# A change to a kernel

A Trainium2 kernel in Tile. Each change is traced through the code before it is run; then its result is given, and at the end why.

## The inputs

The reference program's inputs, by name, type and shape:

~~~text
x: float32 [32, 128, 512]
cond_1024: float32 [32, 512]
L0_cond_ln_g: float32 [512]
L0_cond_ln_b: float32 [512]
L0_cond_Wg: float32 [512, 512]
L0_cond_bg: float32 [512]
L0_cond_Wb: float32 [512, 512]
L0_cond_bb: float32 [512]
L0_cond_Wqkv: float32 [1536, 512]
L0_cond_bqkv: float32 [1536]
L0_cond_Wp: float32 [512, 512]
L0_cond_bp: float32 [512]
L0_cond_W1: float32 [2048, 512]
L0_cond_b1: float32 [2048]
L0_cond_W2: float32 [512, 2048]
L0_cond_b2: float32 [512]
L1_cond_norm1_w: float32 [512]
L1_cond_film1_w: float32 [512, 1024]
L1_cond_film1_b: float32 [1024]
L1_cond_q_w: float32 [512, 512]
L1_cond_q_b: float32 [512]
L1_cond_k_w: float32 [512, 512]
L1_cond_k_b: float32 [512]
L1_cond_v_w: float32 [512, 512]
L1_cond_v_b: float32 [512]
L1_cond_proj_w: float32 [512, 512]
L1_cond_proj_b: float32 [512]
L1_cond_norm2_w: float32 [512]
L1_cond_film2_w: float32 [512, 1024]
L1_cond_film2_b: float32 [1024]
L1_cond_mlp_w1: float32 [512, 2048]
L1_cond_mlp_b1: float32 [2048]
L1_cond_mlp_w2: float32 [2048, 512]
L1_cond_mlp_b2: float32 [512]
~~~

## The kernel

This version passes the check below.

~~~python
from contextlib import ExitStack
import concourse.bass as bass
import concourse.tile as tile
from concourse import mybir
from concourse.bass import ts
from concourse.masks import make_identity
from concourse._compat import with_exitstack
FP = mybir.dt.float32
FR = mybir.dt.float32r
AF = mybir.ActivationFunctionType
ALU = mybir.AluOpType
AX = mybir.AxisListType
B, N, D = 32, 128, 512
P = 128
KC = D // P
HEADS, HD = 16, 32
F = 4 * D
FC = F // P
G = 4
NG = B // G
EPS_LN = 1e-5
EPS_RMS = 1e-6
ISD = float(D) ** -0.5
C_BQ0, C_BK0, C_BV0, C_BK1, C_BV1, C_B1 = range(0, 24, 4)
NCOLS = C_B1 + FC
(R_BG, R_LNG, R_LNB, R_BB, R_SC1, R_SH1, R_N1, R_SC2, R_SH2, R_N2,
 R_BP0, R_BP1, R_B2, R_BQ1) = range(14)
PARTS = ((0, 0), (0, 1), (1, 0))
@with_exitstack
def cond_seq_kernel(ctx: ExitStack, tc, x, condT, wcond, w0, w1, wk1, wm1, wm2, cols, rows, out):
    nc = tc.nc
    ctx.enter_context(nc.allow_non_contiguous_dma(reason="broadcast rows"))
    const = ctx.enter_context(tc.tile_pool(name="const", bufs=1))
    big = ctx.enter_context(tc.tile_pool(name="big", bufs=19))
    dp = ctx.enter_context(tc.tile_pool(name="dp", bufs=6))
    pp = ctx.enter_context(tc.tile_pool(name="pp", bufs=8))
    lp = ctx.enter_context(tc.tile_pool(name="lp", bufs=7))
    sm = ctx.enter_context(tc.tile_pool(name="sm", bufs=4))
    dram = ctx.enter_context(tc.tile_pool(name="dram", bufs=1, space=bass.MemoryType.DRAM))
    ps_mm = ctx.enter_context(tc.tile_pool(name="ps_mm", bufs=2, space=bass.MemoryType.PSUM))
    ps_s = ctx.enter_context(tc.tile_pool(name="ps_s", bufs=2, space=bass.MemoryType.PSUM))
    ps_e = ctx.enter_context(tc.tile_pool(name="ps_e", bufs=4, space=bass.MemoryType.PSUM))
    def mm_tile(name):
        return ps_mm.tile([P, D], FP, tag="mm", name=name)
    def s_tile(name):
        return ps_s.tile([P, D], FP, tag="s", name=name)
    def e_bank(name):
        return ps_e.tile([P, D], FP, tag="e", name=name)
    def w_tile(name, dt=FR, shape=(P, KC, D)):
        return big.tile(list(shape), dt, tag="w", name=name)
    def d_tile(name, dt=FR, shape=(P, 2, D)):
        return dp.tile(list(shape), dt, tag="d", name=name)
    def p_tile(name, dt=FP, shape=(P, D)):
        return pp.tile(list(shape), dt, tag="p", name=name)
    def l_tile(name, dt=FP, shape=(P, D)):
        return lp.tile(list(shape), dt, tag="l", name=name)
    def r_tile(name):
        return const.tile([P, D], FP, tag="row", bufs=3, name=name)
    def chunks(t, n=KC):
        return t.rearrange("p (c f) -> p c f", c=n)
    def load(t, src, by=None):
        (by or nc.sync).dma_start(out=t, in_=src)
        return t
    def row_of(r, n=P, make=p_tile):
        t = make(f"row{r}")
        load(t[:n], rows[r].partition_broadcast(n))
        return t
    ident = const.tile([P, P], FP, name="ident")
    make_identity(nc, ident)
    nc.scalar.preload_act_table_set("natural_log_exp_and_others")
    neghalf = const.tile([P, 1], FP, name="neghalf")
    nc.gpsimd.memset(neghalf, -0.5)
    ones = const.tile([P, P], FP, name="ones")
    nc.gpsimd.memset(ones, 1.0)
    col = load(const.tile([P, NCOLS], FP, name="col"), cols)
    cT = load(const.tile([P, KC, B], FP, name="cT"), condT)
    pick = const.tile([P, G, P], FR, name="pick")
    rootd = const.tile([P, HD], FP, name="rootd")
    nc.vector.memset(rootd, float(D) ** 0.5)
    nmx = [const.tile([P, 4, 32], FP, name=f"nmx{j}") for j in range(2)]
    for t in nmx:
        nc.gpsimd.memset(t, 0.0)
    def split_sb(pair, sl, src, eng=None):
        hi, lo = (t[sl] for t in pair)
        nc.vector.tensor_copy(hi, src)
        (eng or nc.gpsimd).tensor_tensor(lo, src, hi.bitcast(FP), ALU.subtract)
    def split_ps(pair, sl, ps):
        hi, lo = (t[sl] for t in pair)
        nc.scalar.copy(hi, ps)
        nc.vector.tensor_tensor(lo, ps, hi.bitcast(FP), ALU.subtract)
    def w_pair(name):
        return w_tile(f"{name}h"), w_tile(f"{name}l")
    def d_pair(name):
        t = d_tile(name)
        return t[:, 0], t[:, 1]
    def load_split(name, src):
        pair = w_pair(name)
        for k in range(KC):
            st = load(p_tile(f"{name}s{k}"), src[:, k])
            split_sb(pair, (slice(None), k), st, nc.vector if k % 2 else nc.gpsimd)
        return pair
    def split_w(pair, raw, k, eng):
        hi, lo = (t[:, k] for t in pair)
        nc.scalar.copy(hi, raw[:, k])
        eng.tensor_tensor(lo, raw[:, k], hi.bitcast(FP), ALU.subtract)
    def sub(pair, *sl):
        return tuple(t[(slice(None), *sl)] for t in pair)
    def mm3(make, terms, done=None):
        calls = [(a[pa], b[pb]) for a, b in terms for pa, pb in PARTS]
        n = len(calls)
        st = {}
        def call(j):
            if j == 0:
                st["ps"] = make()
            nc.tensor.matmul(st["ps"], *calls[j], start=(j == 0), stop=(j == n - 1))
            if j == n - 1 and done:
                done(st["ps"])
        return [lambda j=j: call(j) for j in range(n)]
    def blocks(stream, n):
        def block(j):
            for call in stream[j : j + n]:
                call()
        return [lambda j=j: block(j) for j in range(0, len(stream), n)]
    def run(*streams):
        order = sorted(
            ((j + 0.5) / len(s), i, j) for i, s in enumerate(streams) for j in range(len(s))
        )
        for _, i, j in order:
            streams[i][j]()
    mod = [dram.tile([B, 2, D], FP, name=f"mod{j}") for j in range(2)]
    def cond_l0(wc, rows4, sel4):
        ps, psg = mm_tile("psc"), mm_tile("pscg")
        for q in (0, 96):
            nc.tensor.matmul(ps[q : q + B], sel4[:, q : q + 32], rows4, start=True, stop=False)
        nc.tensor.matmul(psg[:64], sel4[:, 32:96], rows4, start=True, stop=True)
        lng, lnb, a, b = (p_tile(f"c{nm}")[:B] for nm in ("lng", "lnb", "a", "b"))
        nc.scalar.copy(lng, psg[:B])
        nc.scalar.copy(lnb, psg[32 : 32 + B])
        yield
        for k in range(KC):
            for j, q in enumerate((0, 96)):
                nc.tensor.matmul(
                    ps[q : q + B], cT[:, k, :], wc[k // 2][:, 2 * j + k % 2],
                    start=False, stop=(k == KC - 1),
                )
        nc.scalar.copy(b, ps[96 : 96 + B])
        pairs = d_tile("cs")
        def parts(j, t):
            nc.sync.dma_start(out=mod[0][:, j], in_=t)
            nc.vector.tensor_copy(pairs[:B, j], t)
            nc.vector.tensor_tensor(
                pairs[32 : 32 + B, j], t, pairs[:B, j].bitcast(FP), ALU.subtract
            )
        nc.vector.tensor_tensor(a, ps[:B], lng, ALU.mult)
        parts(0, a)
        yield [pairs[: 2 * B, 0]]
        nc.vector.tensor_tensor(lnb, ps[:B], lnb, ALU.mult)
        nc.vector.tensor_tensor(b, b, lnb, ALU.add)
        parts(1, b)
        yield [pairs[: 2 * B, 1]]
    def cond_w(j):
        return load(w_tile(f"wc{j}", FP), wcond[:, j])
    def cond_layer(i, r_sc, r_sh, r_n):
        ws = [cond_w(2 + 2 * i + j) for j in range(2)]
        a = p_tile(f"ca{i}")
        for j, r in enumerate((r_sc, r_sh)):
            load(a[32 * j : 32 * j + 32], rows[r].partition_broadcast(32))
        n = row_of(r_n, B)[:B]
        def work():
            ps = mm_tile(f"psc{i}")
            for k in range(KC):
                for j in range(2):
                    nc.tensor.matmul(
                        ps[32 * j : 32 * j + 32], cT[:, k, :], ws[j][:, k],
                        start=(k == 0), stop=(k == KC - 1),
                    )
            nc.vector.tensor_tensor(a[: 2 * B], ps[: 2 * B], a[: 2 * B], ALU.add)
            nc.vector.scalar_tensor_tensor(a[:B], a[:B], 1.0, n, ALU.add, ALU.mult)
            if i == 1:
                turning.append(a)
                return
            for j in range(2):
                nc.sync.dma_start(out=mod[1 + i][:, j], in_=a[32 * j : 32 * j + 32])
        return work
    mod2d = dram.tile([P, KC, 2 * B], FP, name="mod2d")
    turning = []
    def cond_turn():
        (a,) = turning
        ps, t = s_tile("pscT"), p_tile("caT")
        for c in range(KC):
            nc.tensor.transpose(
                ps[:, ts(c, 2 * B)], a[: 2 * B, ts(c, P)], ident[: 2 * B, : 2 * B]
            )
        n = 2 * B * KC
        nc.scalar.copy(t[:, :n], ps[:, :n])
        nc.sync.dma_start(out=mod2d.rearrange("p c b -> p (c b)"), in_=t[:, :n])
    def mod_rows(layer, b):
        t = d_tile(f"mod{layer}_{b}", FP)
        load(
            t.rearrange("p a d -> p (a d)"),
            mod[layer][b].rearrange("a d -> (a d)").partition_broadcast(P),
        )
        return t[:, 0], t[:, 1]
    xs = [[x[ts(b, P), :] for b in range(B)]]
    for n in range(2):
        xs.append([dram.tile([P, D], FP, name=f"xs{n}_{b}") for b in range(B)])
    def load_x(layer, b, tag="x"):
        return load(l_tile(f"{tag}{layer}_{b}"), xs[layer][b])
    def stats_of(name, t, kind):
        st = sm.tile([P, 6], FP, tag="st", name=f"st{name}")
        nc.vector.bn_stats(st, t)
        mv = sm.tile([P, 2], FP, tag="mv", name=f"mv{name}")
        nc.vector.bn_aggr(mv, st)
        v = sm.tile([P, 1], FP, tag="v", name=f"v{name}")
        if kind == "ln":
            nc.vector.tensor_scalar(v, mv[:, 1:2], EPS_LN, None, ALU.add)
        else:
            nc.vector.scalar_tensor_tensor(
                v, mv[:, 0:1], mv[:, 0:1], mv[:, 1:2], ALU.mult, ALU.add
            )
            nc.vector.tensor_scalar(v, v, EPS_RMS, None, ALU.add)
        r = sm.tile([P, 1], FP, tag="r", name=f"r{name}")
        nc.gpsimd.tensor_tensor(r, v, neghalf, ALU.pow)
        return mv[:, 0:1], r
    hs = {}
    def spread(name, parts, b, sel):
        ps = mm_tile(name)
        nc.tensor.matmul(ps, sel[:, b], parts, start=True, stop=True)
        return ps
    class Prep:
        def __init__(self, layer, b, X=None, modulation=None):
            self.layer, self.b, self.name = layer, b, f"n{layer}_{b}"
            self.X = load_x(layer, b) if X is None else X
            self.sc, self.sh = modulation or mod_rows(layer, b)
            if layer == 1 and b % G == 0:
                us1[b // G] = sm.tile([P, G], FP, tag="us", name=f"us{self.name}")
        def stats(self):
            self.m, self.r = stats_of(self.name, self.X, "rms" if self.layer else "ln")
        def first(self):
            self.stats()
            self.scaled()
        def scaled(self):
            m = self.m
            self.h = p_tile(f"h{self.name}")
            if self.layer == 0:
                nc.vector.scalar_tensor_tensor(
                    self.h, self.X, m, self.sc, ALU.subtract, ALU.mult
                )
        def second(self):
            h, r = self.h, self.r
            if self.layer == 0:
                nc.vector.scalar_tensor_tensor(h, h, r, self.sh, ALU.mult, ALU.add)
                return
            nc.vector.scalar_tensor_tensor(h, self.X, r, self.sc, ALU.mult, ALU.mult)
            nc.gpsimd.tensor_tensor(h, h, self.sh, ALU.add)
        def third(self):
            if self.layer != 1:
                return
            g, i = divmod(self.b, G)
            nc.vector.scalar_tensor_tensor(
                self.X, self.h, 1.0, wu, ALU.mult, ALU.mult, accum_out=us1[g][:, i : i + 1]
            )
        def rest(self):
            g, i = divmod(self.b, G)
            if i == 0:
                hs[self.layer, g] = (
                    w_pair(self.name),
                    w_tile(f"{self.name}f", FP) if self.layer == 1 else None,
                )
            pair, full = hs[self.layer, g]
            ps = s_tile(f"pst{self.name}")
            for c in range(KC):
                nc.tensor.transpose(ps[:, ts(c, P)], self.h[:, ts(c, P)], ident)
            sl = (slice(None), slice(None), ts(i, P))
            if self.layer == 1:
                hi, lo = (t[sl] for t in pair)
                nc.scalar.copy(full[sl], chunks(ps))
                nc.scalar.copy(hi, chunks(ps))
                nc.gpsimd.tensor_tensor(lo, full[sl], hi.bitcast(FP), ALU.subtract)
            else:
                split_ps(pair, sl, chunks(ps))
    us1 = {}
    def prep(*a):
        p = Prep(*a)
        p.first()
        p.second()
        p.third()
        return p.rest
    row0 = r_tile("row0")
    wu = r_tile("wu")
    row1 = r_tile("row1")
    W0 = {}
    qk, vs, es, os_, mT = {}, {}, {}, {}, {}
    def weighted(name, w, o):
        acc = p_tile(name)
        nc.vector.tensor_scalar(acc, w[0], col[:, o : o + 1], None, ALU.mult)
        for k in range(1, KC):
            nc.vector.scalar_tensor_tensor(
                acc, w[k], col[:, o + k : o + k + 1], acc, ALU.mult, ALU.add
            )
        return acc
    def over_rows(name, acc):
        ps = mm_tile(name)
        nc.tensor.matmul(ps, ones, acc, start=True, stop=True)
        return ps
    def l0_row(got):
        acc, bp = got
        nc.vector.scalar_tensor_tensor(
            row0, over_rows("psrow0", acc), ISD, bp, ALU.mult, ALU.add
        )
    def values0(b):
        g, i = divmod(b, G)
        hT = hs[0, g][0]
        def done(ps):
            if i == 0:
                vs[g] = w_tile(f"v{g}", FP)
            nc.scalar.copy(vs[g][:, i], ps)
        return mm3(
            lambda: mm_tile(f"psv{b}"),
            [(sub(hT, k, ts(i, P)), sub(W0["v"], k)) for k in range(KC)],
            done,
        )
    def qk0(s):
        g, c = divmod(s, KC)
        hT = hs[0, g][0]
        qk[s] = d_tile(f"qk{s}", FP)
        streams = []
        for a, (nm, bias) in enumerate((("q", C_BQ0), ("k", C_BK0))):
            def done(ps, a=a, bias=bias):
                nc.scalar.activation(
                    qk[s][:, a], ps, AF.Identity, bias=col[:, bias + c : bias + c + 1], scale=1.0
                )
            streams.append(mm3(
                lambda nm=nm: mm_tile(f"ps{nm}{s}"),
                [(sub(W0[nm], k, ts(c, P)), sub(hT, k)) for k in range(KC)],
                done,
            ))
        return streams
    def energies(s):
        banks = [e_bank(f"pse{s}_{r}") for r in range(4)]
        q, k = qk[s][:, 0], qk[s][:, 1]
        def call(i, r):
            nc.tensor.matmul(
                banks[r][:, ts(i, P)],
                q[32 * r : 32 * r + 32, ts(i, P)],
                k[32 * r : 32 * r + 32, ts(i, P)],
                start=True, stop=True,
            )
        run([lambda i=i, r=r: call(i, r) for i in range(G) for r in range(4)])
        t = nmx[s % 2]
        nm = sm.tile([P, 4, G], FP, tag="nm", name=f"nm{s}")
        for r in range(4):
            nc.vector.tensor_reduce(nm[:, r], chunks(banks[r]), AX.X, ALU.max, negate=True)
        nc.vector.tensor_copy(t[:, :, :G].bitcast(FR), nm)
        nc.vector.tensor_tensor(t[:, :, G : 2 * G], nm, t[:, :, :G], ALU.subtract)
    def maxima(s):
        ps = e_bank(f"psm{s}")[:, :P]
        nc.tensor.transpose(ps, nmx[s % 2].rearrange("p r j -> p (r j)"), ident)
        mT[s] = sm.tile([P, P], FR, tag="mT", name=f"mT{s}", bufs=2)
        nc.scalar.copy(mT[s], ps)
    def exponentials(s):
        banks = [e_bank(f"pst{s}_{r}") for r in range(4)]
        q, k = qk[s][:, 0], qk[s][:, 1]
        for i in range(G):
            for r in range(4):
                rr = slice(32 * r, 32 * r + 32)
                nc.tensor.matmul(
                    banks[r][:, ts(i, P)], pick[rr, i], mT[s][rr], start=True, stop=False
                )
            for r in range(4):
                rr = slice(32 * r, 32 * r + 32)
                nc.tensor.matmul(
                    banks[r][:, ts(i, P)], k[rr, ts(i, P)], q[rr, ts(i, P)],
                    start=False, stop=True,
                )
        es[s] = []
        for r in range(4):
            e = p_tile(f"e{s}_{r}")
            nc.scalar.activation(e, banks[r], AF.Exp)
            es[s].append(e)
    def heads_out(s):
        g, c = divmod(s, KC)
        e, v = es.pop(s), vs[g]
        if c == 0:
            os_[g] = w_pair(f"o{g}")
        pso, pss = s_tile(f"pso{s}"), s_tile(f"pss{s}")
        for i in range(G):
            for r in range(4):
                rr = slice(32 * r, 32 * r + 32)
                nc.tensor.matmul(
                    pso[rr, ts(i, P)], v[:, i, 32 * (4 * c + r) : 32 * (4 * c + r) + 32],
                    e[r][:, ts(i, P)], start=True, stop=True,
                )
        for r in range(4):
            nc.tensor.matmul(
                pss[32 * r : 32 * r + 32], rootd, e[r], start=True, stop=True
            )
        w = p_tile(f"rs{s}")
        nc.scalar.activation(w, pss, AF.Ln)
        nc.scalar.activation(w, w, AF.Exp, scale=-1.0)
        nc.vector.tensor_tensor(pss, pss, w, ALU.mult)
        nc.vector.tensor_tensor(w, pso, w, ALU.mult)
        nc.vector.scalar_tensor_tensor(w, pss, 2.0, w, ALU.subtract, ALU.mult, reverse0=True)
        hi, lo = (t[:, c] for t in os_[g])
        nc.scalar.copy(hi, w)
        nc.gpsimd.tensor_tensor(lo, w, hi.bitcast(FP), ALU.subtract)
    class End:
        def __init__(self, b, late=False):
            self.b = b
            self.X = load_x(0, b, "xe")
            if not late:
                self.sc, self.sh = mod_rows(0, b)
        def bias(self):
            nc.gpsimd.tensor_tensor(self.X, self.X, row0, ALU.add)
        def stream(self):
            g, i = divmod(self.b, G)
            def done(ps):
                self.ps = ps
            return mm3(
                lambda: mm_tile(f"psp{self.b}"),
                [(sub(os_[g], k, ts(i, P)), sub(W0["p"], k)) for k in range(KC)],
                done,
            )
        def add(self):
            nc.vector.tensor_tensor(self.X, self.ps, self.X, ALU.add)
        def put_off(self):
            self.held = dram.tile([P, D], FP, name=f"held{self.b}")
            nc.sync.dma_start(out=self.held, in_=self.X)
        def take_up(self):
            self.X = load(l_tile(f"xl{self.b}"), self.held)
            self.sc, self.sh = mod_rows(0, self.b)
        def first(self):
            X = self.X
            m, self.r = stats_of(f"e{self.b}", X, "ln")
            self.t = p_tile(f"te{self.b}")
            nc.vector.scalar_tensor_tensor(self.t, X, m, self.sc, ALU.subtract, ALU.mult)
            nc.gpsimd.tensor_tensor(X, X, self.sh, ALU.add)
        def second(self):
            X = self.X
            nc.vector.scalar_tensor_tensor(X, self.t, self.r, X, ALU.mult, ALU.add)
            nc.sync.dma_start(out=xs[1][self.b], in_=X)
    cq = const.tile([P, KC], FP, name="cq")
    W1 = {}
    def l1_wu(acc):
        nc.scalar.copy(wu, over_rows("pswu", acc))
    w1d = [dram.tile([P, KC, D], FP, name=f"w1dm{q}") for q in "hl"]
    def l1_m(a, bb):
        banks = [e_bank(f"psm{c}") for c in range(KC)]
        def call(k, c):
            nc.tensor.matmul(
                banks[c], a[k][:, ts(c, P)], bb[k], start=(k == 0), stop=(k == KC - 1)
            )
        def done(c):
            pair = d_pair(f"w1m{c}")
            split_ps(pair, (slice(None),), banks[c])
            for t, q in zip(pair, w1d):
                nc.sync.dma_start(out=q[:, c], in_=t.bitcast(FP))
        return [lambda k=k, c=c: call(k, c) for k in range(KC) for c in range(KC)], done
    def l1_load():
        W1["m"] = w_pair("w1m")
        for t, q in zip(W1["m"], w1d):
            load(t.bitcast(FP), q)
    def l1_vp(a, bb, c):
        if c == 0:
            W1["vp"] = w_pair("w1vp")
        ps = mm_tile(f"psvp{c}")
        for k in range(KC):
            nc.tensor.matmul(ps, a[:, k], bb[k], start=(k == 0), stop=(k == KC - 1))
        split_ps(W1["vp"], (slice(None), c), ps)
    def l1_cq(c):
        w, bq = load(p_tile(f"wk{c}"), wk1[:, c]), row_of(R_BQ1)
        def work():
            nc.vector.scalar_tensor_tensor(
                w, w, 1.0, bq, ALU.mult, ALU.mult, accum_out=cq[:, c : c + 1]
            )
        return work
    def l1_row(got):
        acc, bp = got
        nc.vector.tensor_tensor(row1, over_rows("psrow1", acc), bp, ALU.add)
    Ts, V1, S1 = {}, {}, {}
    def keys1(g):
        hT = hs[1, g][0]
        Ts[g] = w_tile(f"T{g}", FP)
        calls = []
        for c in range(KC):
            def done(ps, c=c):
                nc.scalar.activation(
                    Ts[g][:, c], ps, AF.Identity, bias=cq[:, c : c + 1], scale=1.0
                )
            calls.append(mm3(
                lambda c=c: (e_bank if g or c else mm_tile)(f"psT{g}_{c}"),
                [(sub(W1["m"], k, ts(c, P)), sub(hT, k)) for k in range(KC)],
                done,
            ))
        return calls
    def values1(g):
        hT = hs[1, g][0]
        calls = []
        for i in range(G):
            def done(ps, i=i):
                if i % 2 == 0:
                    V1[g, "t"] = w_tile(f"V{g}_{i}", FR, (P, 2, 2, D))
                t = V1[g, "t"]
                V1[g, i] = t[:, i % 2, 0], t[:, i % 2, 1]
                split_ps(V1[g, i], (slice(None),), ps)
            calls.append(mm3(
                lambda i=i: mm_tile(f"psV{g}_{i}"),
                [(sub(hT, k, ts(i, P)), sub(W1["vp"], k)) for k in range(KC)],
                done,
            ))
        return calls
    def scores1(g):
        full = hs[1, g][1]
        ps = e_bank(f"pss{g}")
        S1[g] = ps
        def call(i, c):
            nc.tensor.matmul(
                ps[:, ts(i, P)], Ts[g][:, c, ts(i, P)], full[:, c, ts(i, P)],
                start=(c == 0), stop=(c == KC - 1),
            )
        return [lambda i=i, c=c: call(i, c) for i in range(G) for c in range(KC)]
    def softmax1(g):
        ps, us = S1[g], us1[g]
        nm = sm.tile([P, G], FP, tag="nm", name=f"nm1_{g}")
        nc.vector.tensor_reduce(nm, chunks(ps), AX.X, ALU.max)
        nc.vector.tensor_tensor(nm, nm, us, ALU.add)
        nc.vector.tensor_tensor(nm, us, nm, ALU.subtract)
        nc.vector.tensor_scalar(nm, nm, ISD, None, ALU.mult)
        total = sm.tile([P, G], FP, tag="total", name=f"total1_{g}")
        e = p_tile(f"e1_{g}")
        for i in range(G):
            nc.scalar.activation(
                e[:, ts(i, P)], ps[:, ts(i, P)], AF.Exp,
                bias=nm[:, i : i + 1], scale=ISD, accum_out=total[:, i : i + 1],
            )
        S1[g] = e, total
    def divided1(g):
        e, total = S1[g]
        inv = sm.tile([P, G], FP, tag="inv", name=f"inv1_{g}")
        nc.vector.reciprocal(inv, total)
        nc.vector.tensor_tensor(
            chunks(e), chunks(e), inv[:, :, None].to_broadcast([P, G, P]), ALU.mult
        )
        S1[g] = e
    def turn1(g):
        e = S1[g]
        pst = s_tile(f"psaT{g}")
        for i in range(G):
            nc.tensor.transpose(pst[:, ts(i, P)], e[:, ts(i, P)], ident)
        aT = d_pair(f"aT{g}")
        split_ps(aT, (slice(None),), pst)
        S1[g] = aT
    class Out:
        def __init__(self, b):
            self.b = b
            self.X = load_x(1, b, "xe")
        def bias(self):
            nc.gpsimd.tensor_tensor(self.X, self.X, row1, ALU.add)
        def stream(self):
            X = self.X
            g, i = divmod(self.b, G)
            def done(ps):
                nc.vector.tensor_tensor(X, ps, X, ALU.add)
                nc.sync.dma_start(out=xs[2][self.b], in_=X)
            return mm3(
                lambda: e_bank(f"pso1_{self.b}"), [(sub(S1[g], ts(i, P)), V1[g, i])], done
            )
    NA, FH, NP = 7, FC // 2, NG // 2
    C_A11, C_A12, C_S2, C_S3, C_A22, C_S1, C_S4 = range(NA)
    ad = dram.tile([FH, 2, P, NA * 2 * P], FP, name="ad")
    hTd = [dram.tile([P, KC, P], FP, name=f"hTd{b}") for b in range(B)]
    wb, At, Bt, ud = {}, {}, {}, {}
    class Weights:
        SLOTS = ((C_A11, 0), (C_A12, 1), (C_A22, 3), (C_S1, 3), (C_S3, 2), (C_S2, 0), (C_S4, 1))
        SUMS = {
            1: ((3, 2, 3, ALU.add),),
            2: ((2, 0, 2, ALU.subtract), (0, 3, 0, ALU.subtract)),
            3: ((1, 1, 0, ALU.subtract),),
        }
        TURNS = ((0, 1), (2,), (3,), (4, 5), (6,))
        def __init__(self, n):
            self.n = n
            self.q, self.k = divmod(n, 2)
            self.t = w_tile(f"wm{n}", FP)
            for j in range(2):
                load(self.t[:, 2 * j : 2 * j + 2], wm1[:, self.q + 2 * j, self.k :: 2])
        def heads(self, j):
            self.his = []
            for u in self.TURNS[j]:
                c, slot = self.SLOTS[u]
                hi = l_tile(f"wmh{self.n}{c}", FR)
                nc.scalar.copy(hi, self.t[:, slot])
                self.put(c, 0, hi)
                self.his.append((c, slot, hi))
        def tails(self, j):
            for c, slot, hi in self.his:
                lo = l_tile(f"wml{self.n}{c}", FR)
                nc.gpsimd.tensor_tensor(lo, self.t[:, slot], hi.bitcast(FP), ALU.subtract)
                self.put(c, 1, lo)
            for o, a, b, op in self.SUMS.get(j, ()):
                nc.gpsimd.tensor_tensor(self.t[:, o], self.t[:, a], self.t[:, b], op)
        def put(self, c, part, t):
            dst = ad[4 * self.q : 4 * self.q + 4, part, :, (2 * c + self.k) * P : (2 * c + self.k + 1) * P]
            nc.sync.dma_start(
                out=dst.rearrange("f p j -> p f j"), in_=chunks(t.bitcast(FP))
            )
    def a_load(n, h):
        t = w_tile(f"A{n}{'hl'[h]}").rearrange("p c f -> p (c f)")[:, : NA * 2 * P]
        load(t.bitcast(FP), ad[n % FH, h])
        At.setdefault(n, []).append(t.rearrange("p (c k f) -> p c k f", c=NA, k=2))
    class Tokens:
        def __init__(self, b):
            self.b, self.X = b, load_x(2, b)
        def first(self):
            _, r = stats_of(f"n2_{self.b}", self.X, "rms")
            self.h = p_tile(f"h2_{self.b}")
            nc.vector.tensor_scalar(self.h, self.X, r, None, ALU.mult)
        def rest(self):
            b = self.b
            ps, t = s_tile(f"pst2_{b}"), l_tile(f"hT2_{b}")
            for c in range(KC):
                nc.tensor.transpose(ps[:, ts(c, P)], self.h[:, ts(c, P)], ident)
            for c in range(KC):
                o = 2 * B * c + b
                nc.scalar.activation(
                    t[:, ts(c, P)], ps[:, ts(c, P)], AF.Identity,
                    bias=mod2[:, o + B : o + B + 1], scale=mod2[:, o : o + 1],
                )
            nc.sync.dma_start(out=hTd[b], in_=chunks(t))
    class Columns:
        def __init__(self, n, i):
            self.n, self.i = n, i
            self.r = [
                load(p_tile(f"hT{n}_{i}{j}", FP, (P, KC, P)), hTd[2 * G * n + G * j + i])
                for j in range(2)
            ]
        def work(self):
            n, i = self.n, self.i
            if i == 0:
                Bt[n] = [w_pair(f"B{n}{nm}") for nm in "xuv"]
                t = w_tile(f"B{n}y")
                Bt[n].append((t[:, :2], t[:, 2:]))
            r1, r2 = self.r
            t = d_tile(f"T{n}_{i}", FP, (P, 2 * KC, P))
            nc.vector.tensor_tensor(t[:, 0:2], r2[:, :2], r1[:, :2], ALU.subtract)
            nc.vector.tensor_tensor(t[:, 2:4], r2[:, 2:], r2[:, :2], ALU.subtract)
            nc.vector.tensor_tensor(t[:, 4:6], r2[:, 2:], t[:, 0:2], ALU.subtract)
            nc.vector.tensor_tensor(t[:, 6:8], t[:, 4:6], r1[:, 2:], ALU.subtract)
            for pair, src, eng in zip(
                Bt[n],
                (r1, t[:, :4], t[:, 4:], r2[:, 2:]),
                (nc.gpsimd, nc.gpsimd, nc.vector, nc.vector),
            ):
                hi, lo = (p[:, :, ts(i, P)] for p in pair)
                nc.scalar.copy(hi, src)
                eng.tensor_tensor(lo, src, hi.bitcast(FP), ALU.subtract)
    def hidden(n, fp):
        x, u, v, y = Bt[n]
        A = At.pop(n * FH + fp)
        cols_of = {C_A11: (x, 0), C_A12: (x, 2), C_S2: (v, 0), C_S3: (u, 2), C_A22: (v, 2), C_S1: (u, 0), C_S4: (y, 0)}
        t, late = {}, []
        def gelu(nm, half, f):
            nc.scalar.activation(
                t[nm], t[nm], AF.Gelu, bias=col[:, C_B1 + f : C_B1 + f + 1], scale=1.0
            )
            if half:
                ud[n, f] = dram.tile([P, D], FP, name=f"ud{n}_{f}")
                nc.sync.dma_start(out=ud[n, f], in_=t[nm])
                return
            us[f] = whole_u(n, 0, f, t[nm], late)
        def done(c, ps):
            if c == C_A11:
                t["a"] = p_tile(f"ca{n}_{fp}")
                nc.scalar.copy(t["a"], ps)
            elif c == C_A12:
                t["11"] = p_tile(f"c11{n}_{fp}")
                nc.vector.tensor_tensor(t["11"], ps, t["a"], ALU.add)
                gelu("11", 0, fp)
            elif c == C_S2:
                nc.vector.tensor_tensor(t["a"], ps, t["a"], ALU.add)
            elif c == C_S3:
                t["b"] = p_tile(f"cb{n}_{fp}")
                nc.vector.tensor_tensor(t["b"], ps, t["a"], ALU.add)
                late.pop()()
            elif c == C_A22:
                t["21"] = p_tile(f"c21{n}_{fp}")
                nc.vector.tensor_tensor(t["21"], t["b"], ps, ALU.subtract)
                gelu("21", 0, fp + FH)
            elif c == C_S1:
                nc.vector.tensor_tensor(t["a"], ps, t["a"], ALU.add)
                nc.vector.tensor_tensor(t["b"], ps, t["b"], ALU.add)
                gelu("b", 1, fp + FH)
            else:
                nc.vector.tensor_tensor(t["a"], ps, t["a"], ALU.add)
                late.pop()()
                gelu("a", 1, fp)
        us = {}
        products = [
            mm3(
                lambda c=c: (s_tile if c % 2 else mm_tile)(f"psh{n}_{fp}{c}"),
                [
                    (tuple(a[:, c, k] for a in A), sub(cols_of[c][0], cols_of[c][1] + k))
                    for k in range(2)
                ],
                lambda ps, c=c: done(c, ps),
            )
            for c in range(NA)
        ]
        return products, us
    def whole_u(n, half, f, t, late):
        pair = d_pair(f"u{n}{half}_{f}s")
        nc.scalar.copy(pair[0], t)
        late.append(
            lambda: nc.vector.tensor_tensor(pair[1], t, pair[0].bitcast(FP), ALU.subtract)
        )
        return pair
    def weighted_u(accs, f, u, first, last):
        def call(i, j):
            pa, pb = PARTS[j]
            nc.tensor.matmul(
                accs[i], u[pa][:, ts(i, P)], wb[f // 4][pb][:, f % 4, :],
                start=(first and j == 0), stop=(last and j == len(PARTS) - 1),
            )
        return [lambda i=i, j=j: call(i, j) for i in range(G) for j in range(len(PARTS))]
    class Sums:
        def __init__(self, h):
            self.h = h
            self.X = [load_x(2, h * G + i, "xe") for i in range(G)]
        def bias(self):
            for X in self.X:
                nc.gpsimd.tensor_tensor(X, X, row2, ALU.add)
        def end(self, accs):
            for i, X in enumerate(self.X):
                nc.vector.tensor_tensor(X, accs[i], X, ALU.add)
                nc.sync.dma_start(out=out[ts(self.h * G + i, P), :], in_=X)
    def banks(h):
        return [e_bank(f"acc{h}_{i}") for i in range(G)]
    def wb_piece(f):
        q, k = divmod(f, 4)
        if k == 0:
            wb[q] = w_pair(f"w2b{q}")
        st = load(p_tile(f"w2b{f}s"), wm2[:, q, k])
        split_sb(wb[q], (slice(None), k), st)
    def layer2(n, started=None):
        state = {"prep": None}
        last = n + 1 == NP
        us, accs, late = {}, None, []
        def hook(fp, j):
            b = 2 * G * (n + 1) + fp
            if not last:
                if j == 0:
                    state["prep"] = Tokens(b)
                if j == 2:
                    state["prep"].first()
                if j == 5:
                    state["prep"].rest()
            if n == 0 and fp + 1 < FH and j in (1, 4):
                wb_piece(fp + 1 + (FH if j == 4 else 0))
            if fp == FH - 1 and j == 2:
                state["sums"] = Sums(2 * n)
            if fp == FH - 1 and j == 6:
                state["sums"].bias()
        for fp in range(FH):
            if fp == 0 and started:
                us.update(started)
                for j in range(NA):
                    hook(fp, j)
            else:
                products, u = hidden(n, fp)
                w2 = []
                if fp:
                    accs = accs or banks(2 * n)
                    for f in (fp - 1, fp - 1 + FH):
                        w2 += weighted_u(accs, f, us.pop(f), f == 0, False)
                for j in range(NA):
                    run(products[j])
                    run(w2[j * len(w2) // NA : (j + 1) * len(w2) // NA])
                    hook(fp, j)
                us.update(u)
            for h in range(2):
                if n * FH + fp + 2 < NP * FH:
                    a_load(n * FH + fp + 2, h)
        def take(f):
            if f < FC:
                raw_u[f] = load(p_tile(f"ur{n}_{f}"), ud[n, f])
        def split(f):
            if f < FC:
                us2[f] = whole_u(n, 1, f, raw_u.pop(f), late)
                late.pop()()
        raw_u, us2 = {}, {}
        for f in range(3):
            take(f)
        split(0)
        for f in (FH - 1, FC - 1):
            run(weighted_u(accs, f, us.pop(f), False, f == FC - 1))
        state["sums"].end(accs)
        accs = banks(2 * n + 1)
        columns = {}
        for f in range(FC):
            take(f + 3)
            split(f + 1)
            i, q = divmod(f - 1, 3)
            if not last and 0 <= i < G and q == 0:
                columns[i] = Columns(n + 1, i)
            if not last and 0 <= i < G and q == 2:
                columns[i].work()
            if f == 11:
                state["sums"] = Sums(2 * n + 1)
            if f == 14:
                state["sums"].bias()
            run(weighted_u(accs, f, us2.pop(f), f == 0, f == FC - 1))
        state["sums"].end(accs)
    STEPS = KC * NG
    ENGINES = mybir.EngineType
    ordered = {ENGINES.PE, ENGINES.DVE, ENGINES.Activation, ENGINES.Pool}
    def by_chunk(tiles, j):
        return [tiles[k // 2][:, 2 * j + k % 2] for k in range(KC)]
    def load_two(name, src):
        tiles = [w_tile(f"{name}{h}", FP) for h in range(2)]
        for k in range(KC):
            dst = tiles[k // 2].rearrange("p (j k) d -> p j k d", j=2)[:, :, k % 2]
            load(dst, src[:, :2, k])
        return tiles
    raw, L1 = {}, {}
    with tc.manual_schedule(engines=ordered):
        rows4 = p_tile("rows4")[:4]
        load(rows4, rows[R_BG : R_BB + 1])
        w1r = load_two("w1r", w1)
        l1a, l1b = (by_chunk(w1r, j) for j in range(2))
        wc = load_two("wc", wcond)
        X0 = [load_x(0, i) for i in range(G)]
        sel4 = p_tile("sel4")[:4, :P]
        nc.vector.tensor_copy(
            sel4.rearrange("p (r j) -> p r j", r=4), ident[:4, :4, None].to_broadcast([4, 4, 32])
        )
        sel = p_tile("sel", FR, (P, G, P))[: 2 * B]
        for j in range(2):
            nc.vector.tensor_copy(
                sel[32 * j : 32 * j + B],
                ident[32 * j : 32 * j + B, 32 * j : 32 * j + G, None].to_broadcast([B, G, P]),
            )
        cond = cond_l0(wc, rows4, sel4)
        next(cond)
        product, product_end = l1_m(l1a, l1b)
        run(product[:8])
        for r in range(4):
            rows_r = slice(32 * r, 32 * r + 32)
            nc.vector.tensor_tensor(
                pick[rows_r],
                ident[rows_r, 32 * r : 32 * r + G, None].to_broadcast([32, G, P]),
                ident[rows_r, 32 * r + G : 32 * r + 2 * G, None].to_broadcast([32, G, P]),
                ALU.add,
            )
        preps = [Prep(0, i, X0[i], (None, None)) for i in range(G)]
        parts = next(cond)
        for nm, j in (("q", 0), ("k", 1), ("v", 2)):
            raw[nm] = load(w_tile(f"w0r{nm}", FP), w0[:, j], nc.scalar)
        preps[0].stats()
        parts += next(cond)
        preps[1].stats()
        W0.update({nm: w_pair(f"w0{nm}") for nm in "qk"})
        for i, p in enumerate(preps):
            p.sc, p.sh = (spread(f"spread{i}{j}", parts[j], i, sel) for j in range(2))
            p.scaled()
            p.second()
            if i + 2 < G:
                preps[i + 2].stats()
            run(product[8 + 2 * i : 10 + 2 * i])
            if i:
                preps[i - 1].rest()
            if i == 1:
                for k in range(KC):
                    split_w(W0["q"], raw["q"], k, nc.gpsimd)
        preps[-1].rest()
        for k in range(KC):
            split_w(W0["k"], raw["k"], k, nc.vector)
        first = [Prep(0, G), Prep(0, G + 1)]
        raw["p"] = load(w_tile("w0rp", FP), w0[:, 3])
        W0["v"] = w_pair("w0v")
        for k in range(KC):
            if k % 2 == 0:
                product_end(k)
                product_end(k + 1)
            split_w(W0["v"], raw["v"], k, nc.vector if k == 3 else nc.gpsimd)
        for stream in qk0(0):
            run(stream)
        for p in first:
            p.first()
            p.second()
        run(values0(0))
        run(values0(1))
        first[0].rest()
        for i in range(2, G):
            run(values0(i))
        W0["p"] = w_pair("w0p")
    ready = first[1]
    def l1_chunk(j, c):
        return load(d_tile(f"w1c{j}_{c}", FP, (P, KC, P)), w1[:, j, :, ts(c, P)])
    def row_stage():
        t = load(w_tile("w1r3", FP), w1[:, 3])
        L1[3] = [t[:, k] for k in range(KC)]
    def stage(work, get):
        def begin():
            got = get()
            return lambda: work(got)
        return begin
    extras = {
        0: stage(l1_wu, lambda: weighted("wwu", l1a, C_BK1)),
        1: stage(
            l0_row,
            lambda: (weighted("wrow0", [raw["p"][:, k] for k in range(KC)], C_BV0), row_of(R_BP0)),
        ),
        2: lambda: cond_layer(0, R_SC1, R_SH1, R_N1),
        3: lambda: cond_layer(1, R_SC2, R_SH2, R_N2),
        26: row_stage,
        27: stage(l1_row, lambda: (weighted("wrow1", L1[3], C_BV1), row_of(R_BP1))),
    }
    for c in range(KC):
        extras[8 + 2 * c] = lambda c=c: L1.update(cq=l1_cq(c))
        extras[9 + 2 * c] = lambda: L1["cq"]()
        extras[STEPS - KC + c] = stage(
            lambda a, c=c: l1_vp(a, L1[3], c), lambda c=c: l1_chunk(2, c)
        )
    FIRST1 = STEPS - G - 1
    def coming(s):
        if s + G + 2 < B:
            return Prep(0, s + G + 2)
        return Prep(1, s - FIRST1) if s >= FIRST1 else None
    W_FIRST, W_STEPS = 4, len(Weights.TURNS)
    with tc.manual_schedule(engines=ordered):
        new, end = coming(0), None
        staged = None
        for s in range(STEPS):
            q, k = qk0(s + 1) if s + 1 < STEPS else ([], [])
            energies(s)
            if ready:
                ready.third()
                ready.rest()
            if new:
                new.first()
            if end:
                end.bias()
            run(q)
            if s == STEPS - 1:
                staged()
                staged = None
            maxima(s)
            if end:
                run(end.stream())
                end.add()
                end.first()
            elif staged:
                staged()
                staged = None
            if new:
                new.second()
            wn, wj = divmod(s - W_FIRST, W_STEPS)
            if 0 <= wn < KC:
                weights.heads(wj)
                weights.tails(wj)
            exponentials(s)
            if end:
                end.second()
            if s == 0:
                staged = extras[0]()
            if s < KC:
                split_w(W0["p"], raw["p"], s, nc.gpsimd)
            coming_stage = extras[s + 1]() if s + 1 in extras else None
            run(k)
            if s == STEPS - 1:
                K = keys1(0)
                run(K[0])
            heads_out(s)
            ready, new = new, coming(s + 1) if s + 1 < STEPS else None
            end = End(s + 1 - G, s + 1 == STEPS) if s + 1 >= G else None
            if s + G < B:
                run(values0(s + G))
            if staged:
                staged()
            staged = coming_stage
            if s == 3:
                cond_turn()
            wn, wj = divmod(s + 1 - W_FIRST, W_STEPS)
            if 0 <= wn < KC and wj == 0:
                weights = Weights(wn)
            if s == STEPS - 2:
                l1_load()
        ends = [end]
        ready.third()
        ready.rest()
        new = Prep(1, G + 1)
        for u in range(3 * G - 1):
            if u % 3 == 0:
                new.first()
                ready, new = new, Prep(1, G + 2 + u // 3)
            elif u % 3 == 1 and u < 9:
                ready.second()
            i, q = divmod(u, 2)
            if i < G and q:
                ends[i].bias()
                run(ends[i].stream())
                ends[i].add()
                ends[i].put_off()
                if i + 1 < G:
                    ends.append(End((NG - 1) * G + i + 1, True))
            else:
                if u == 2 * (G - 1):
                    V = values1(0)
                run(K[i + 1] if i + 1 < G else V[max(i - G + 1, u - 2 * G + 1)])
            if u % 3 == 2 and u < 9:
                ready.third()
                ready.rest()
        mod2 = r_tile("mod2")
        load(mod2[:, : 2 * B * KC], mod2d.rearrange("p c b -> p (c b)"))
        at = [(2, 5), (3, 5), (4, 1), (4, 5), (5, 1), (5, 5), (6, 0), (6, 1)]
        batches = [0, 4, 1, 5, 2, 6, 3, 7]
        tokens, columns = {}, {}
        for g in range(NG - 1):
            K, V = keys1(g + 1), values1(g + 1)
            outs = []
            run(scores1(g))
            softmax1(g)
            for u in range(2 * G):
                slot = 2 * G * g + u
                for (ga, ua), b in zip(at, batches):
                    when = slot - 2 * G * ga - ua
                    if when == -2:
                        tokens[b] = Tokens(b)
                    if when == 0:
                        tokens[b].first()
                if 0 < u <= G:
                    outs.append(Out(g * G + u - 1))
                late = ends[g] if g < G else None
                if late and u == 0:
                    late.take_up()
                if late and u == 2:
                    late.first()
                if late and u == 4:
                    late.second()
                if u % 2 == 0:
                    if ready:
                        ready.second()
                elif new:
                    new.first()
                run(K[u] if u < G else V[u - G])
                if u % 2:
                    if ready:
                        ready.third()
                        ready.rest()
                    ready, new = new, Prep(1, new.b + 1) if new and new.b + 1 < B else None
                for (ga, ua), b in zip(at, batches):
                    if slot - 2 * G * ga - ua == 1:
                        tokens[b].rest()
                if u == 0:
                    divided1(g)
                if u == 1:
                    turn1(g)
                if 2 <= u <= G + 1:
                    outs[u - 2].bias()
                if 3 <= u <= 6:
                    run(outs[u - 3].stream())
                if g == NG - 2:
                    if u in (2, 3, 4, 6):
                        columns[u] = Columns(0, min(u - 2, G - 1))
                    if u - 1 in columns:
                        columns[u - 1].work()
                    if u >= 6:
                        a_load(0, u - 6)
        g = NG - 1
        outs = [Out(g * G + i) for i in range(G)]
        for f in (0, FH):
            wb_piece(f)
        for h in range(2):
            a_load(1, h)
        run(scores1(g))
        softmax1(g)
        products, started = hidden(0, 0)
        for j in range(3):
            run(products[j])
        divided1(g)
        run(products[3])
        turn1(g)
        for o in outs:
            o.bias()
        run(products[4])
        for i, o in enumerate(outs):
            run(o.stream())
            if i < 2:
                run(products[5 + i])
        row2 = load(r_tile("row2"), rows[R_B2].partition_broadcast(P))
        for n in range(NP):
            layer2(n, started if n == 0 else None)
def kernel(**inputs):
    import numpy as np
    import concourse.bacc as bacc
    from concourse.bass_utils import run_bass_kernel_spmd
    a = {k: np.asarray(v) for k, v in inputs.items()}
    def by_parts(*ws):
        w = np.concatenate(ws, axis=1)
        k, m = w.shape
        return w.reshape(k // P, P, m // D, D).transpose(1, 2, 0, 3)
    def chunked(v):
        return v.reshape(-1, P).T
    wqkv = a["L0_cond_Wqkv"].reshape(D, 3, D)
    bqkv = a["L0_cond_bqkv"].reshape(D, 3)
    f1b, f2b = a["L1_cond_film1_b"], a["L1_cond_film2_b"]
    cols = np.concatenate(
        [
            chunked(v)
            for v in (
                bqkv[:, 0], bqkv[:, 1], bqkv[:, 2],
                a["L1_cond_k_b"], a["L1_cond_v_b"], a["L1_cond_mlp_b1"],
            )
        ],
        axis=1,
    )
    rows = np.stack(
        [
            a["L0_cond_bg"], a["L0_cond_ln_g"], a["L0_cond_ln_b"], a["L0_cond_bb"],
            f1b[:D], f1b[D:], a["L1_cond_norm1_w"], f2b[:D], f2b[D:], a["L1_cond_norm2_w"],
            a["L0_cond_bp"], a["L1_cond_proj_b"], a["L1_cond_mlp_b2"], a["L1_cond_q_b"],
        ]
    )
    feeds = {
        "x": a["x"].reshape(B * N, D),
        "condT": a["cond_1024"].reshape(B, KC, P).transpose(2, 1, 0),
        "wcond": by_parts(
            a["L0_cond_Wg"].T, a["L0_cond_Wb"].T, a["L1_cond_film1_w"], a["L1_cond_film2_w"]
        ),
        "w0": by_parts(wqkv[:, 0].T, wqkv[:, 1].T, wqkv[:, 2].T, a["L0_cond_Wp"].T),
        "w1": by_parts(
            a["L1_cond_q_w"].T, a["L1_cond_k_w"].T, a["L1_cond_v_w"].T, a["L1_cond_proj_w"]
        ),
        "wk1": a["L1_cond_k_w"].reshape(KC, P, D).transpose(1, 0, 2),
        "wm1": by_parts(a["L1_cond_mlp_w1"]),
        "wm2": a["L1_cond_mlp_w2"].reshape(4, KC, P, D).transpose(2, 0, 1, 3),
        "cols": cols,
        "rows": rows,
    }
    nc = bacc.Bacc("TRN2", target_bir_lowering=False, num_devices=1, dynamic_dma_scratch_size=4096)
    arrays, args = {}, []
    for name, v in feeds.items():
        v = np.ascontiguousarray(v)
        arrays[f"in_{name}"] = v
        args.append(
            nc.dram_tensor(
                f"in_{name}", v.shape, mybir.dt.from_np(v.dtype), kind="ExternalInput"
            ).ap()
        )
    args.append(nc.dram_tensor("out_dram", (B * N, D), FP, kind="ExternalOutput").ap())
    with tile.TileContext(nc, schedule_with_timeline_sim=True) as tc:
        cond_seq_kernel(tc, *args)
    r = run_bass_kernel_spmd(nc, [arrays], core_ids=[0])
    return r.results[0]["out_dram"].reshape(B, N, D)
~~~

## The check

Each version is built for the chip and then run in the instruction-level simulator with its race detector on. The run must end, and the outputs must be finite and agree with the reference within bounds. A version can fail by a data race, a semaphore race, a deadlock, NaN or inf, wrong values, a read of memory that it has not written, or a refusal by the build. The simulator fills memory that was never written with NaN and refuses most reads of bytes that still belong to an earlier tile. Tile gives a tile its slot at its first write; tiles of one tag take their slots in the order in which the code first writes them, while other ready work may be reordered; a deadlock over slots is found when the kernel is built. The race detector takes semaphore waits and drains, with what follows from them, as order. Queue order serves between TensorE's matmuls and transposes, except in the row-tile case below; on another engine it does not order a compute instruction's write after an earlier compute instruction's read, whatever the distance. It also counts as data races, when nothing orders them, two engines on one PSUM bank and 32-partition quadrant, reads included; two matmuls from different row tiles of one tiling mode into one bank and quadrant; and two Pool instructions in which different Q7 cores both read or both write the same 16 partitions, the cores being counted from each operand's start partition. A wait on an engine's compute instruction covers its earlier compute instructions. Most reads of SBUF or PSUM bytes last written under another tensor's name are refused, padding included.

## Change 1, to the kernel above

~~~diff
--- before.py
+++ after.py
@@ -7,6 +7,7 @@
 from concourse._compat import with_exitstack
 FP = mybir.dt.float32
 FR = mybir.dt.float32r
+U16 = mybir.dt.uint16
 AF = mybir.ActivationFunctionType
 ALU = mybir.AluOpType
 AX = mybir.AxisListType
@@ -612,18 +613,25 @@
         def __init__(self, b):
             self.b, self.X = b, load_x(2, b)
         def first(self):
-            _, r = stats_of(f"n2_{self.b}", self.X, "rms")
-            self.h = p_tile(f"h2_{self.b}")
-            nc.vector.tensor_scalar(self.h, self.X, r, None, ALU.mult)
+            b, X = self.b, self.X
+            _, r = stats_of(f"n2_{b}", X, "rms")
+            nc.vector.tensor_scalar(X, X, r, None, ALU.mult)
+            halves = p_tile(f"h2_{b}", U16, (P, 2, D))
+            nc.scalar.copy(halves, X.bitcast(U16).rearrange("p (d e) -> p e d", e=2))
+            self.make = p_tile if b < 2 * G else l_tile
+            self.t = self.make(f"hT2_{b}", U16, (P, 2 * KC, P))
+            nc.sync.dma_start_transpose(out=self.t, in_=halves.rearrange("p e d -> p (e d)"))
         def rest(self):
             b = self.b
-            ps, t = s_tile(f"pst2_{b}"), l_tile(f"hT2_{b}")
-            for c in range(KC):
-                nc.tensor.transpose(ps[:, ts(c, P)], self.h[:, ts(c, P)], ident)
+            t = self.make(f"hm2_{b}")
+            nc.vector.tensor_copy(
+                t.bitcast(U16).rearrange("p (f e) -> p e f", e=2),
+                self.t.rearrange("p (e c) f -> p e (c f)", e=2),
+            )
             for c in range(KC):
                 o = 2 * B * c + b
                 nc.scalar.activation(
-                    t[:, ts(c, P)], ps[:, ts(c, P)], AF.Identity,
+                    t[:, ts(c, P)], t[:, ts(c, P)], AF.Identity,
                     bias=mod2[:, o + B : o + B + 1], scale=mod2[:, o : o + 1],
                 )
             nc.sync.dma_start(out=hTd[b], in_=chunks(t))
@@ -1012,8 +1020,8 @@
                 ready.rest()
         mod2 = r_tile("mod2")
         load(mod2[:, : 2 * B * KC], mod2d.rearrange("p c b -> p (c b)"))
-        at = [(2, 5), (3, 5), (4, 1), (4, 5), (5, 1), (5, 5), (6, 0), (6, 1)]
-        batches = [0, 4, 1, 5, 2, 6, 3, 7]
+        at = [(1, 5), (2, 5), (3, 5), (4, 1), (4, 5), (5, 1), (5, 5), (6, 0)]
+        batches = [0, 1, 4, 5, 2, 6, 3, 7]
         tokens, columns = {}, {}
         for g in range(NG - 1):
             K, V = keys1(g + 1), values1(g + 1)
@@ -1049,7 +1057,7 @@
                         ready.rest()
                     ready, new = new, Prep(1, new.b + 1) if new and new.b + 1 < B else None
                 for (ga, ua), b in zip(at, batches):
-                    if slot - 2 * G * ga - ua == 1:
+                    if slot - 2 * G * ga - ua == 2:
                         tokens[b].rest()
                 if u == 0:
                     divided1(g)
@@ -1060,20 +1068,21 @@
                 if 3 <= u <= 6:
                     run(outs[u - 3].stream())
                 if g == NG - 2:
-                    if u in (2, 3, 4, 6):
-                        columns[u] = Columns(0, min(u - 2, G - 1))
+                    if u in (1, 2, 3, 5):
+                        columns[u] = Columns(0, min(u - 1, G - 1))
                     if u - 1 in columns:
                         columns[u - 1].work()
-                    if u >= 6:
-                        a_load(0, u - 6)
+                    if u == 6:
+                        for h in range(2):
+                            a_load(0, h)
         g = NG - 1
         outs = [Out(g * G + i) for i in range(G)]
+        run(scores1(g))
+        softmax1(g)
         for f in (0, FH):
             wb_piece(f)
         for h in range(2):
             a_load(1, h)
-        run(scores1(g))
-        softmax1(g)
         products, started = hidden(0, 0)
         for j in range(3):
             run(products[j])
~~~

### Trace

1. The diff, in order.
- `U16` is a new dtype name.
- `Tokens.first` scales X in place (tag "l"), has ScalarE split the halfwords into a "p" tile `halves`, and transposes by DMA on nc.sync into `self.t` ("p" for b < 8, otherwise "l").
- `Tokens.rest` merges the halfwords on VectorE into `hm2` (same tag as `self.t`). The four activations then run in place and the store to `hTd[b]` stays. The "s" PSUM tile and four TensorE transposes go.
- `at` and `batches` change, and `rest` runs two slots after `first`.
- `Columns` is created at u = 1, 2, 3, 5, and both `a_load(0, h)` now stand at u == 6.
- `scores1(7)` and `softmax1(7)` now precede `wb_piece` and `a_load(1, h)`.

2. Shapes and halfword order. X is [128, 512] fp32, so its U16 view is [128, 1024]. `"p (d e) -> p e d"` gives [128, 2, 512], matching `halves` at 2·512·2 = 2048 bytes, one "p" slot. The transpose input is [128, 1024]. Output [128, 8, 128] holds column block m of the input at index m, with m = 4e + c. `"p (e c) f -> p e (c f)"` gives [128, 2, 512] with inner index 128c + token. The target `"p (f e) -> p e f"` puts half e of element 128c + token at U16 position 2(128c + token) + e. Both sides use the same e, so each float is rebuilt at feature 128c + p. This is the layout that `t[:, ts(c, P)]` and the scale column `o = 2*B*c + b` expect.

3. Are the bits preserved? ScalarE and VectorE compute in fp32, and integers up to 65535 lie below 2^24, so uint16 to uint16 is exact on both. No operand is seen as a float while split, so NaN patterns do not arise. `copy` needs no special activation set. All operands are in SBUF, so the narrow PSUM write rule does not apply.

4. Is the DMA transpose legal? The Trainium skill's DMA page asks for HWDGE, an SBUF destination, a 2-byte dtype, partitions in multiples of 16 and 32-byte alignment. Here: nc.sync, SBUF, uint16, 128 partitions, and 2048-byte tiles. An SBUF source appears there as a DmaTranspose form. Whether the builder accepts this three-dimensional output is not shown in the printed lines; the block form is the natural one for a 1024-wide input.

5. Could two transpose streams overlap? Only `nc.sync.dma_start_transpose` issues them, so there is one descriptor stream. There are no collectives or remote writes. The corruption case needs a second stream, and none exists.

6. Who writes each byte before it is read? `halves` is written whole by ScalarE, `self.t` whole by the DMA, and `hm2` whole by the merge, since e covers 0 and 1 with 512 positions each. Each activation reads and writes its own 128-column slice in one instruction. VectorE to ScalarE, ScalarE to DMA, and DMA to VectorE are tile dependencies that receive semaphores. The in-place change to X does not reach `Sums` or `Out`, which load their own copies from DRAM.

7. Token schedule against `xs[2]`. Slot = 8g + u.
- First: b = 0 at (1,5), slot 13, is loaded at slot 11. `Out(0)` streamed at g = 0, u = 3, and its store precedes.
- Middle: b = 4 at (3,5) is loaded at slot 27, and `Out(4)` ran in g = 1.
- Last: b = 7 at (6,0) is loaded at slot 46, computed at 48 and finished at 50. `Out(7)` ran in g = 1.
- `mod2` is loaded before the loop.

8. Are `hTd` blocks written before `Columns` reads them? Finishing slots for b = 0, 1, 4, 5, 2, 6, 3, 7 are 15, 23, 31, 35, 39, 43, 47, 50. Columns i = 0 at slot 49 needs 0 and 4; i = 1 at 50 needs 1 and 5; i = 2 at 51 needs 2 and 6; i = 3 at 53 (`min(4, 3)`) needs 3 and 7. All are traced earlier. Work for i = 3 falls at u = 6, before `layer2`.

9. The "l" tag, 7 slots. The new early token is loaded at (1,3). Live there: two Prep X, `Out` X 0 and 1, the late End X, the token X and `Out` X 2: seven. `ready.third()` then ends one, and the stream at u = 3 ends another, before `Out` 3 at u = 4. Groups 2 and 3 have this same load, so the count does not depend on the move. The transposed token has left "l" here. In `layer2` at fp = 7, token X ends with the ScalarE copy at j = 2; `self.t` plus four `Sums` makes five, and `hm2` makes six. None waits on a later instruction of an ordered engine.

10. The "p" tag, 8 slots. Around (4,1), `e1`, h, `halves` and `self.t` make four. In g = 6 the Preps are finished: the Prep for b is rested at slot 2(b−8)+1, so 31 at slot 47. At u = 2: `self.t` of b = 7, `hm2`, and four `Columns` tiles, six in all. The first pair ends with its work in the same slot. There is room for the next two.

11. The "w" tag, 19 slots, since `Bt[0]` (7 tiles) now appears at u = 2. Live then: W1 m 2, vp 2, hs[1,7] 3, Ts[7] 1, V6 2, giving 10, plus 7 = 17. After u = 3, m leaves (15). V7 adds two by u = 6 (17 even if V6 stays), and V6 is gone after the u = 6 stream (15). Both A0 tiles then give 17. u = 7 ends vp and the hs pair: 13. `scores1(7)` frees Ts and full: 11. The wb pairs and A1 add 4 + 2 = 17. The move lowers the peak rather than raising it.

12. The moved `scores1(7)`. Its bank comes from `e_bank`, after the g = 6 outs and keys in both orders. `e1_7` now precedes the two `w2b` stages in "p": after the last `Columns` work, these three plus ca, c11 and cb stay under 8. The score inputs Ts[7] and full[7] were complete in g = 6 and earlier. VectorE order is softmax, then the splits; the splits feed only later `wb` reads.

13. "sm" and "d". The token's st, mv, v and r live briefly, with 4 slots per tag beside one Prep's. In g = 6, "d" holds `aT` and at most two T tiles of 6. The removed PSUM tile takes with it only its own transposes and reads.

14. Engine cycles. `first` leaves the copy on ScalarE and the DMA on the unordered SP queue. The merge comes two slots later on VectorE, and its data depend only on earlier work, that of VectorE, ScalarE and GpSimd (the `pow` for `r`) among it. In `layer2` the gap is j = 2 to j = 5. No cycle forms.

15. Weighing. No fault was found. The riskiest new access is the SBUF-to-SBUF transpose into [128, 8, 128]; it is closed by `self.t.rearrange("p (e c) f -> p e (c f)", e=2)` matching the block order, with builder acceptance as the residual risk. A pass is forecast, with a build refusal as the leading alternative.

Verdict before the run: it passes the check (chance of passing: 80 in 100).

### Result

The version passed the check. It also gave the right result on a Trainium2 chip.

## Why change 1 passed

A near version deadlocked:

~~~text
DeadlockException: Deadlock detected!
Tile row2_9963 (needed by I-9964, InstDMACopy from kernel.py::63) is waiting for a slot of tag 'row' of pool 'const' (bufs=3); all of that tag's slots are held by mod2_7501, row1_174, wu_173.
Tile hm2_5_9006 (needed by I-9007, InstTensorCopy from kernel.py::626) is waiting for a slot of tag 'l' of pool 'lp' (bufs=7); all of that tag's slots are held by hT2_5_8894, x1_26_8934, x1_27_9002, x2_2_8965, xe1_16_8896, xe1_17_8946, xe1_18_8967.
If the tiles on a line above must be live at the same time, raise bufs= for their tag or give some of them another tag.
  line 1159, in kernel: with tile.TileContext(nc, schedule_with_timeline_sim=True) as tc:
~~~

From that version to this one:

~~~diff
--- before.py
+++ after.py
@@ -619,9 +619,10 @@
             halves = p_tile(f"h2_{b}", U16, (P, 2, D))
             nc.scalar.copy(halves, X.bitcast(U16).rearrange("p (d e) -> p e d", e=2))
-            self.t = l_tile(f"hT2_{b}", U16, (P, 2 * KC, P))
+            self.make = p_tile if b < 2 * G else l_tile
+            self.t = self.make(f"hT2_{b}", U16, (P, 2 * KC, P))
             nc.sync.dma_start_transpose(out=self.t, in_=halves.rearrange("p e d -> p (e d)"))
         def rest(self):
             b = self.b
-            t = l_tile(f"hm2_{b}")
+            t = self.make(f"hm2_{b}")
             nc.vector.tensor_copy(
                 t.bitcast(U16).rearrange("p (f e) -> p e f", e=2),
~~~

The tight place is tag `l`, seven slots, at g = 4, u = 3 (slot 35). There `tokens[5].rest()` writes `hm2_5`. Live X tiles are x1_26, x1_27, x2_2 (loaded for its `first` at slot 37), xe1_16, xe1_17 and xe1_18: six.

In the near version `hT2_5` was also an `l_tile`, the seventh. The message lists exactly these holders while `hm2_5` waits. `hT2_5` ends only with the merge into `hm2_5`. xe1_16 ends only after `run(outs[u - 3].stream())`, which is written later in the same slot, and its VectorE add stands behind the merge in an ordered engine. The other X tiles also end with later work, so no slot could come free. The row2 line is likely a consequence: work after the stalled point never lets go of a `row` slot.

`self.make = p_tile if b < 2 * G else l_tile` puts both tiles of tokens 0 to 7 in tag `p`, which has eight slots and room there. In `layer2` the Prep, End and Out tiles are gone, so `l_tile` fits: one `hT2`, four `Sums` and one `hm2` make six.

The slot rule, a slot at first write, comes from the check's text; the holders come from the message.

The trace in hindsight. The forecast was right. Step 9 decided it with "The transposed token has left "l" here", yet before `layer2` it counted only the u = 3 crossing of groups 1 to 3, and left out the new Prep loaded at the end of u = 3. The point that broke the near version, g = 4, u = 3, was not counted; with the tiles in `p` it holds six of seven. Steps 8, 10 and 11 recount correctly. Step 4 left builder acceptance of the three-dimensional transpose output open; the pass settles that, and the chip run gave the right result.

To carry over. When a change gives a pipelined stage a second tile in a shared tag, count that tag's live tiles at every slot where the stage's later write falls, including tiles that the same slot releases only further down on an ordered engine.
